# A change to a kernel

A Trainium2 kernel in raw Bass. Each change is traced through the code before it is run; then its result is given, and at the end why.

## The inputs

From the reference program:

~~~python
kernel_name = 'mk_xattn_ffn_d2_seqx_r4_3a98b7'
~~~

The reference program's inputs, by name, type and shape:

~~~text
x: float32 [4, 512, 512]
ctx_2048: float32 [4, 512, 512]
mask_BxS2_bk0: bool [4, 512]
L0_ffn_gate_w: float32 [1408, 512]
L0_ffn_up_w: float32 [1408, 512]
L0_ffn_down_w: float32 [512, 1408]
L0_ffn_gate_s: float32 [1408]
L0_ffn_up_s: float32 [1408]
L0_ffn_down_s: float32 [512]
L1_ffn_w_gate: float32 [2048, 512]
L1_ffn_w_up: float32 [2048, 512]
L1_ffn_w_down: float32 [512, 2048]
~~~

## The kernel

This version passes the check below. Parts that the changes do not touch are left out, as marked.

~~~python
import concourse.bass as bass
from concourse import mybir
from contextlib import ExitStack
T, D, B, S2 = 2048, 512, 4, 512
I0, I1 = 1408, 2048
P = 128
NT = T // P
TPB = NT // B
KD = D // P
C0, C1 = I0 // P, I1 // P
PAIRS = NT // 2
FP8_MAX, ACT_FLOOR, W_FLOOR = 448.0, 1e-4, 1e-6
Q_EPS, LN_EPS = 1e-5, 1e-5
HALF_OFFSET = 1536.0
ROUND_HALF = 2.0 ** 23 + 0x6600
ROUND_E4M3 = 1.5 * 2.0 ** 20
E4M3_LEAST = 2.0 ** -6
EXPONENT = 0x7F800000
MASKED = -1e30
ISQ_D, ISQ_I1 = float(D) ** -0.5, float(I1) ** -0.5
SM_SCALE = float(D) ** -0.5
def fused_blocks(nc, x, ctx_t, ctx_n, mask, gate_t, up_t, down_t, gate_s, up_s, down_s,
# ... lines 23 to 25 left out
    ALU = mybir.AluOpType
    ACT = mybir.ActivationFunctionType
    AX = mybir.AxisListType
    RMAX, RADD = bass.bass_isa.ReduceOp.max, bass.bass_isa.ReduceOp.add
    with ExitStack() as ctx:
        def sb(name, shape, dt=fp32):
            return ctx.enter_context(nc.sbuf_tensor(name, shape, dt))
        def sem(name):
            return ctx.enter_context(nc.semaphore(name))
        X = sb("X", [P, NT, D])
        H512 = sb("H512", [P, KD, D], fp16)
        H128 = sb("H128", [P, P])
        I32 = sb("I32", [P, P])
        I16 = sb("I16", [P, P], fp16)
        mhalf = sb("mhalf", [P, 1])
# ... lines 41 to 46 left out
        us = sb("us", [P, C0])
        ds_bc = sb("ds_bc", [P, D])
        one_bf = sb("one_bf", [1, P], bf16)
        one_f = sb("one_f", [1, P])
        mbias = sb("mbias", [1, B * S2], bf16)
        vrow = sb("vrow", [1, B])
        valid = sb("valid", [P, B])
# ... lines 54 to 57 left out
        thr = sb("thr", [P, 3])
        nthr = sb("nthr", [P, 3])
        cmx = sb("cmx", [P, B, 16])
        cmxa = sb("cmxa", [P, B, 16])
        cinv = sb("cinv", [P, B, 16])
        csd = sb("csd", [P, B, 16])
        KB = 256
        arena = sb("arena", [P, 161 * KB])
        def cut(kb, words, dt=fp32):
            a = arena[:, int(kb * KB):int(kb * KB) + words]
            return a if dt == fp32 else a.bitcast(dt)
# ... lines 69 to 72 left out
        ds_row = cut(158, 512)[0:1, :]
        ctxT = cut(96, 4096).rearrange("p (e k m) -> p e k m", e=2, k=KD)
        wdq = cut(112, 4096).rearrange("p (e k m) -> p e k m", e=2, k=KD)
# ... lines 76 to 103 left out
        HA = [cut(82 + 8 * u, 2048) for u in range(2)]
        HB = cut(98, 2048)
        HC = [cut(106 + 8 * u, 2048) for u in range(2)]
        hT = cut(122, 2048).rearrange("p (c m) -> p c m", c=C1)
        Y = cut(130, 2048)
        yr = cut(138, 2048)
        yrh = yr.bitcast(fp16).rearrange("p (c m t) -> p c m t", m=P, t=2)
        HD = cut(16, 2048)
# ... lines 112 to 123 left out
        ps = ctx.enter_context(nc.psum_tensor("ps", [P, 8, 512], fp32))
        def bank(i):
            return ps[:, i, :]
        def bank4(i):
            return ps[:, i, :].rearrange("p (k m) -> p k m", k=4)
        x_in = [sem(f"x_in{e}") for e in range(B)]
        x0_in = [sem("x_in_tile0"), sem("x_in_tile1")]
        cT0_in = [sem(f"cT_in0_{b}") for b in range(KD)]
        cT_in, const_in, row_in, had_in = [sem(f"cT_in{e}") for e in range(B)], sem("const_in"), sem("row_in"), sem("had_in")
        c_round, c_pround = sem("c_round"), sem("c_pool_round")
        gu_in, dn_in = sem("gate_up_in"), sem("down_in")
        w1a_in = [sem("w1a_in0"), sem("w1a_in1")]
        w1a_done = sem("w1a_done")
        w1_in = [sem("w1_in0"), sem("w1_in1")]
        w1_mark, w1_done = sem("w1_mark"), sem("w1_done")
        prep, ones_r, mask_r, wdq0_r, wdq_r, eye16 = (
            sem(n) for n in ("prep", "ones_ready", "mask_ready", "wdq0_ready", "wdq_ready", "eye16"))
        ds_ps, ds_r, valid_ps, valid_r = sem("ds_ps"), sem("ds_ready"), sem("valid_ps"), sem("valid_ready")
        c_amax0, c_amax, c_all, c_small, c_scaled, c_grid = (
            sem("c_" + n) for n in ("amax0", "amax", "all", "small", "scaled", "grid"))
        st_step, st_rstd = {}, {}
        for g in "abcd":
            st_step[g], st_rstd[g] = sem(g + "_stat"), sem(g + "_rstd")
# ... lines 147 to 152 left out
            sem("c_" + n) for n in ("xn_ready", "transposed", "xT_ready", "scores", "neg_max", "probs", "probs_transposed", "pT_ready", "readout", "norm", "added"))
# ... lines 154 to 159 left out
        x_v = x.rearrange("(t p) d -> p t d", p=P)
        out_v = out.rearrange("(t p) d -> p t d", p=P)
        def tile_of(t, j):
            return t[:, bass.ds(j, 1), :].rearrange("p a d -> p (a d)")
        def wait(eng, s, v):
            if not isinstance(v, int) or v > 0:
                eng.wait_ge(s, v)
        def tiles(eng, body, lead, lag, start=None):
            first = lag + 2 + lag % 2
            end = NT - lead - (NT - lead) % 2
            for k in range(-lead if start is None else start, first):
                body(k, k % 2)
            with eng.Fori(first // 2, end // 2) as pair:
                for u in range(2):
                    body(2 * pair + u, u)
            for k in range(end, NT + lag):
                body(k, k % 2)
        def blocks(t, e):
            return t[:, e, :, :].rearrange("p k (n m) -> p (k n) m", m=P)
        def spread(t, e):
            return t[:, e, :].unsqueeze(2).to_broadcast([P, 16, P])
        def on(j):
            return not isinstance(j, int) or 0 <= j < NT
        block = ctx.enter_context(nc.Block())
        w1_src = [w.rearrange("(k p) i -> p k i", p=P) for w in (wg_t, wu_t)] + [wd_t.rearrange("(c p) n -> p c n", p=P)]
        def w1_chunk(n):
            if n < 8:
                return w1_src[n // 4][:, n % 4, :]
            return w1_src[2][:, 4 * (n - 8):4 * (n - 8) + 4, :]
        @block.sync
        def _(sp):
            for dst, src in ((I32[:, :], eye), (mhalf[:, :], half)):
                sp.dma_start(dst, src).then_inc(const_in, 16)
            def ctx_load(e):
                if e >= 2:
                    sp.wait_ge(wdq0_r if e == 2 else wdq_r, KD if e == 2 else e - 2)
                sp.dma_start(ctxT[:, e % 2, :, :], ctx_t[e].rearrange("(k p) m -> p k m", p=P)).then_inc(cT_in[e], 16)
            def x_load(e):
                sp.dma_start(X[:, TPB * e:TPB * e + TPB, :], x_v[:, TPB * e:TPB * e + TPB, :]).then_inc(x_in[e], 16)
            for t in range(2):
                sp.dma_start(X[:, t, :], x_v[:, t, :]).then_inc(x0_in[t], 16)
            sp.dma_start(ctxT[:, 0, 3, :], ctx_t[0][3 * P:4 * P, :]).then_inc(cT0_in[3], 16)
            sp.dma_start(X[:, 2:4, :], x_v[:, 2:4, :]).then_inc(x_in[0], 16)
            for dst, src in ((gs[:, :], gate_s), (us[:, :], up_s), (ds_row[:, :], down_s), (cut(156, 512).bitcast(i32)[0:1, :], mask)):
                sp.dma_start(dst, src).then_inc(row_in, 16)
            sp.wait_ge(gu_in, 32)
            ctx_load(1)
            x_load(1)
            for dst, src in ((H128[:, :], had128), (H512[:, :, :], had512.rearrange("(k p) m -> p k m", p=P))):
                sp.dma_start(dst, src).then_inc(had_in, 16)
            x_load(2)
            x_load(3)
            def w1a_load(k):
                if k >= 2:
                    sp.wait_ge(w1a_done, 3 * (k - 1))
                for i in range(2):
                    sp.dma_start(w1a[k % 2][:, i, :], w1_src[i][:, k // 4, D * (k % 4):D * (k % 4) + D]).then_inc(w1a_in[k % 2], 16)
                sp.dma_start(w1a[k % 2][:, 2, :], w1_src[2][:, k, :]).then_inc(w1a_in[k % 2], 16)
            for k in range(NT):
                if k == 2:
                    ctx_load(2)
                elif k == 8:
                    ctx_load(3)
                w1a_load(k)
            sp.wait_ge(mask_r, 2)
            sp.wait_ge(ds_ps, 1)
            sp.wait_ge(a_add, NT)
            for e in range(B):
                if e:
                    sp.wait_ge(ctx2_in, 32 * e)
                for t, src in enumerate((ctx_t, ctx_n)):
                    sp.dma_start(ctxs[:, B - 1 - e, t, :, :], src[e].rearrange("(k p) m -> p k m", p=P)).then_inc(ctx2_in, 16)
            sp.wait_ge(w1a_done, 3 * NT)
            sp.wait_ge(b_add, NT)
            for n in range(12):
                if n >= 2:
                    sp.wait_ge(w1_done, n - 1)
                sp.dma_start(w1raw[n % 2], w1_chunk(n)).then_inc(w1_in[n % 2], 16)
            for j in range(NT):
                sp.wait_ge(d_add, j + 1)
                sp.dma_start(out_v[:, j, :], X[:, j, :]).then_inc(out_done, 16)
            sp.wait_ge(out_done, 16 * NT)
        @block.gpsimd
        def _(pool):
            def root(g, j, u):
                r = room[g]
                pool.wait_ge(st_step[g], 4 * j + 4)
                nc.gpsimd.tensor_tensor(rstd[r][:, u, :], ve[r][:, u, :], mhalf[:, :], ALU.pow).then_inc(st_rstd[g], 1)
            def maxima(e):
                if e == 0:
                    pool.wait_ge(c_amax0, KD)
                else:
                    pool.wait_ge(c_amax, e)
                nc.gpsimd.partition_all_reduce(cmxa[:, e, :], cmx[:, e, :], P, RMAX).then_inc(c_all, 1)
            def context_add(e, b):
                pool.wait_ge(c_grid, 8 * e + 2 * b + 2)
                nc.gpsimd.tensor_tensor(wdq[:, e % 2, b, :], wdq[:, e % 2, b, :], ctxT[:, e % 2, b, :], ALU.add).then_inc(c_pround, 1)
            def context_subtract(e, b):
                pool.wait_ge(c_pround, 8 * (e - 1) + b + 1)
                nc.gpsimd.tensor_tensor(wdq[:, e % 2, b, :], wdq[:, e % 2, b, :], ctxT[:, e % 2, b, :], ALU.subtract).then_inc(c_pround, 1)
            def context_back(e, b):
                pool.wait_ge(c_pround, 8 * (e - 1) + 4 + b + 1)
                part = wdq[:, e % 2, b, :].rearrange("p (n m) -> p n m", m=P)
                last = nc.gpsimd.tensor_tensor(part, part, spread(csd, e)[:, 4 * b:4 * b + 4, :], ALU.mult)
                if b == KD - 1:
                    last.then_inc(wdq_r, 1)
            pool.wait_ge(const_in, 32)
            root("a", 0, 0)
            root("a", 1, 1)
            maxima(0)
            for dst, src, done in ((gW, gate_t.rearrange("(k p) i -> p k i", p=P), gu_in),
                                   (uW, up_t.rearrange("(k p) i -> p k i", p=P), gu_in),
                                   (dW, down_t.rearrange("(c p) n -> p c n", p=P), dn_in)):
                pool.dma_start(dst, src).then_inc(done, 16)
            root("a", 2, 0)
            root("b", 0, 0)
            root("b", 1, 1)
            for g in range(PAIRS - 1):
                n0, n1, e = 2 * g + 2, 2 * g + 3, g // 2 + 1
                ahead = g % 2 == 0 and e < B
                root("a", n1, 1)
                if ahead:
                    maxima(e)
                    context_add(e, 0)
                    context_add(e, 1)
                root("b", n0, 0)
                if ahead:
                    context_add(e, 2)
                    context_add(e, 3)
                    for b in range(3):
                        context_subtract(e, b)
                root("b", n1, 1)
                if n0 + 2 < NT:
                    root("a", n0 + 2, 0)
                if ahead:
                    context_subtract(e, 3)
                    for b in range(KD):
                        context_back(e, b)
            pool.wait_ge(prep, 1)
            nc.gpsimd.partition_all_reduce(wtot[:, :], wsum[:, :], P, RADD).then_inc(prep, 1)
            tiles(pool, lambda k, u: on(k) and root("c", k, u), 0, 0)
            def pool_stages(j, u):
                pool.wait_ge(d_bf0, 2 * j + 2)
                for s, (src, dst) in enumerate(((HB, HA[u]), (HA[u], HD), (HD, HC[u]))):
                    if s:
                        pool.wait_ge(d_bfp, 6 * j + 2 * s)
                    else:
                        wait(pool, d_bfp, 6 * j)
                    if s == 2:
                        wait(pool, d_htp, 4 * j - 4)
# ... lines 310 to 312 left out
            def d_body(k, u):
                if on(k + 2):
                    root("d", k + 2, u)
                if on(k - 1):
                    pool_stages(k - 1, 1 - u)
            tiles(pool, d_body, 2, 1)
        def half_bank(i):
            return ps[:, i, :].bitcast(fp16).rearrange("p (c m) -> p c m", c=8)
        qT_bank = ps[:, 4, 0:256].bitcast(fp16).rearrange("p (k m) -> p k m", k=KD)
        @block.scalar
        def _(act):
            def context_scaled(e, b):
                act.wait_ge(c_small, 2 * e + 2)
                if b == 0:
                    wait(act, a_mm, 4 * e - 4)
                for n in range(4):
                    last = nc.scalar.activation(wdq[:, e % 2, b, n * P:n * P + P], ctxT[:, e % 2, b, n * P:n * P + P], ACT.Copy,
                                                scale=cinv[:, e, 4 * b + n:4 * b + n + 1])
                last.then_inc(c_scaled, 1)
            def first_context_back(b):
                act.wait_ge(c_round, 2 * b + 2)
                for n in range(4):
                    last = nc.scalar.activation(wdq[:, 0, b, n * P:n * P + P], wdq[:, 0, b, n * P:n * P + P], ACT.Copy,
                                                scale=csd[:, 0, 4 * b + n:4 * b + n + 1])
                last.then_inc(wdq0_r, 1)
            def a_scale(j):
                u = j % 2
                act.wait_ge(a_smalls, 3 * j + 3)
                wait(act, a_round, 4 * j - 4)
                for b in range(KD):
                    nc.scalar.activation(a_v[u][:, b * P:b * P + P], a_xn[u][:, b * P:b * P + P], ACT.Copy,
                                         scale=a_sm[:, u, 2, b:b + 1]).then_inc(a_v_r, 1)
            def a_back(j):
                u = j % 2
                act.wait_ge(a_round, 4 * j + 4)
                wait(act, a_tp, j - 1)
                for b in range(KD):
                    nc.scalar.activation(a_xdq[u][:, b * P:b * P + P], a_q[u][:, b * P:b * P + P], ACT.Copy,
                                         scale=a_sm[:, u, 1, b:b + 1]).then_inc(a_xdq_r, 1)
            def a_evac(j):
                act.wait_ge(a_tp, j + 1)
                wait(act, a_mm, j - 1)
                nc.scalar.activation(a_xT[j % 2], bank4(4), ACT.Copy).then_inc(a_xT_r, 1)
# ... lines 356 to 362 left out
            def b_evac(j):
                at = j % 4 * P
                act.wait_ge(b_tp, j + 1)
                wait(act, b_gu, C0 * (j // 2 - 1))
                nc.scalar.activation(xhT[:, :, at:at + P], bank4(2 + j % 2), ACT.Copy).then_inc(b_xh_r, 1)
            def b_silu(g, c):
                n = C0 * g + c
                act.wait_ge(b_gu, n + 1)
                wait(act, b_h_r, n - 1)
                nc.scalar.activation(b_sil[n % 2], bank(n % 2)[:, 0:2 * P], ACT.Silu, scale=gs[:, c:c + 1]).then_inc(b_sil_r, 1)
            def b_high(g, c):
                n, at = C0 * g + c, g % 2 * 2 * P
                act.wait_ge(b_h_r, n + 1)
                if c == 0:
                    wait(act, b_dn, 2 * g - 2)
                nc.scalar.activation(hh[:, c, at:at + 2 * P], b_h[n % 2], ACT.Copy).then_inc(b_hh_r, 1)
            def b_group(g):
                n0, n1, more = 2 * g + 2, 2 * g + 3, g + 1 < PAIRS
                e = g // 2 + 1
                ahead = g % 2 == 0 and e < B
                sums = (0, 0, 3, 5, 8, 10, 13, 16)
                for c in range(C0):
                    b_silu(g, c)
                    if c >= 1:
                        b_high(g, c - 1)
                    if more:
                        if c == 2:
                            a_back(n0)
                        if c == 4:
                            a_evac(n0)
                            a_scale(n1)
                        if c == 7:
                            a_back(n1)
                        if c == 8:
                            a_evac(n1)
                        if ahead and c in (5, 6):
                            context_scaled(e, 2 * c - 10)
                            context_scaled(e, 2 * c - 9)
                        if c in (0, 6, 9):
                            k = sums[g] + (0, 6, 9).index(c)
                            if k < sums[g + 1]:
                                weight_sums(k)
                    elif c == 6:
                        act.wait_ge(valid_ps, 1)
                        nc.scalar.activation(valid[:, :], bank(2)[:, 0:B], ACT.Copy).then_inc(valid_r, 1)
                b_high(g, C0 - 1)
                if more:
                    if n0 + 2 < NT:
                        a_scale(n0 + 2)
                    b_evac(n0)
                    b_evac(n1)
            for b in range(KD - 1):
                act.dma_start(ctxT[:, 0, b, :], ctx_t[0][b * P:b * P + P, :]).then_inc(cT0_in[b], 16)
            context_scaled(0, 0)
            context_scaled(0, 1)
# ... lines 418 to 437 left out
            def c_body(k, u):
                w = 1 - u
                if on(k + 1):
                    act.wait_ge(c_tp, k + 2)
                    wait(act, c_sc, k)
                    nc.scalar.activation(c_xT[w], bank4(w), ACT.Copy).then_inc(c_xT_r, 1)
                if on(k - 1):
                    act.wait_ge(c_ptp, k)
                    wait(act, c_ro, k - 2)
                    nc.scalar.activation(c_pT[w], bank4(4 + w), ACT.Copy).then_inc(c_pT_r, 1)
                if on(k):
                    act.wait_ge(c_neg, 2 * k + 2)
                    wait(act, c_ptp, k - 1)
                    wait(act, c_norm, 2 * k - 2)
                    nc.scalar.activation(c_p[u], bank(2 + u), ACT.Exp, bias=c_sm[:, u, 1:2], scale=SM_SCALE,
                                         accum_out=c_sm[:, u, 2:3]).then_inc(c_p_r, 1)
            tiles(act, c_body, 1, 1)
            def d_silu(k, u, n):
                i = 4 * k + n
                act.wait_ge(d_gu, i + 1)
                wait(act, d_h_r, i - 1)
                nc.scalar.activation(d_sil[n % 2], bank(2 * (n % 2)), ACT.Silu, scale=f_sm[:, u, 4:5]).then_inc(d_sil_r, 1)
# ... lines 460 to 520 left out
        def _(dve):
            V = nc.vector
# ... lines 523 to 532 left out
            def norm(g, j, u, dst, ready):
                r = room[g]
                dve.wait_ge(st_rstd[g], j + 1)
                V.tensor_scalar(dst, tile_of(X, j), mv[r][:, u, 0:1], rstd[r][:, u, :], ALU.subtract, ALU.mult).then_inc(ready, 1)
            def first_context_max(b):
                dve.wait_ge(cT0_in[b], 16)
                V.tensor_reduce(cmx[:, 0, 4 * b:4 * b + 4], ctxT[:, 0, b, :].rearrange("p (n m) -> p n m", m=P), AX.X, ALU.max,
                                apply_absolute_value=True).then_inc(c_amax0, 1)
            def context_max(e):
                dve.wait_ge(cT_in[e], 16)
                V.tensor_reduce(cmx[:, e, :], blocks(ctxT, e % 2), AX.X, ALU.max, apply_absolute_value=True).then_inc(c_amax, 1)
            def context_scales(e):
                dve.wait_ge(c_all, e + 1)
                V.tensor_scalar(csd[:, e, :], cmxa[:, e, :], W_FLOOR, 1.0 / FP8_MAX, ALU.max, ALU.mult).then_inc(c_small, 1)
                dve.wait_ge(c_small, 2 * e + 1)
                V.reciprocal(cinv[:, e, :], csd[:, e, :]).then_inc(c_small, 1)
            def context_grid(e, b):
                w, grid = wdq[:, e % 2, b, :], ctxT[:, e % 2, b, :]
                dve.wait_ge(c_scaled, 4 * e + b + 1)
                V.tensor_scalar(grid.bitcast(i32), w.bitcast(i32), EXPONENT, None, ALU.bitwise_and).then_inc(c_grid, 1)
                dve.wait_ge(c_grid, 8 * e + 2 * b + 1)
                V.tensor_scalar(grid, grid, E4M3_LEAST, ROUND_E4M3, ALU.max, ALU.mult).then_inc(c_grid, 1)
            def first_context_rounding(b):
                w, grid = wdq[:, 0, b, :], ctxT[:, 0, b, :]
                dve.wait_ge(c_grid, 2 * b + 2)
                V.tensor_tensor(w, w, grid, ALU.add).then_inc(c_round, 1)
                dve.wait_ge(c_round, 2 * b + 1)
                V.tensor_tensor(w, w, grid, ALU.subtract).then_inc(c_round, 1)
            def a_stats(j):
                if j < 2:
                    dve.wait_ge(x0_in[j], 16)
                else:
                    dve.wait_ge(x_in[j // 4], 16)
                stats("a", j, j % 2)
            def a_norm(j):
                u = j % 2
                wait(dve, a_v_r, 4 * j - 4)
                wait(dve, a_xdq_r, 4 * j - 4)
                norm("a", j, u, a_xn[u], a_xn_r)
                n = 3 * j
                a, back, to8 = (a_sm[:, u, i, :] for i in range(3))
                dve.wait_ge(a_xn_r, j + 1)
                V.tensor_reduce(a, a_xn[u].rearrange("p (b m) -> p b m", m=P), AX.X, ALU.max,
                                apply_absolute_value=True).then_inc(a_smalls, 1)
                dve.wait_ge(a_smalls, n + 1)
                V.tensor_scalar(back, a, ACT_FLOOR, 1.0 / FP8_MAX, ALU.max, ALU.mult).then_inc(a_smalls, 1)
                dve.wait_ge(a_smalls, n + 2)
                V.reciprocal(to8, back).then_inc(a_smalls, 1)
            def a_rounding(j):
                u, n = j % 2, 4 * j
                dve.wait_ge(a_v_r, 4 * j + 4)
                wait(dve, a_round, n)
                V.tensor_scalar(a_pow.bitcast(i32), a_v[u].bitcast(i32), EXPONENT, None, ALU.bitwise_and).then_inc(a_round, 1)
                dve.wait_ge(a_round, n + 1)
                V.tensor_scalar(a_grid, a_pow, E4M3_LEAST, ROUND_E4M3, ALU.max, ALU.mult).then_inc(a_round, 1)
                dve.wait_ge(a_round, n + 2)
                V.tensor_tensor(a_t, a_v[u], a_grid, ALU.add).then_inc(a_round, 1)
                dve.wait_ge(a_round, n + 3)
                wait(dve, a_xdq_r, 4 * j - 4)
                V.tensor_tensor(a_q[u], a_t, a_grid, ALU.subtract).then_inc(a_round, 1)
            def a_residual(j):
                dve.wait_ge(a_mm, j + 1)
                V.tensor_tensor(tile_of(X, j), tile_of(X, j), bank(5), ALU.add).then_inc(a_add, 1)
            def b_stats(j):
                dve.wait_ge(a_add, j + 1)
                stats("b", j, j % 2)
            def b_norm(j):
                wait(dve, b_tp, j - 3)
                norm("b", j, j % 2, b_xn[j % 4], b_xn_r)
            def b_low(j):
                at = j % 4 * P
                dve.wait_ge(b_xh_r, j + 1)
                V.tensor_tensor(xlT[:, :, at:at + P], bank4(2 + j % 2), xhT[:, :, at:at + P], ALU.subtract).then_inc(b_xl_r, 1)
            V.memset(one_f[:, :], 1.0).then_inc(ones_r, 1)
            V.memset(one_bf[:, :], 1.0).then_inc(ones_r, 1)
            dve.wait_ge(const_in, 32)
            V.tensor_copy(I16[:, :], I32[:, :]).then_inc(eye16, 1)
            a_stats(0)
            a_stats(1)
            for b in (3, 0, 1, 2):
                first_context_max(b)
            a_norm(0)
            context_scales(0)
            a_norm(1)
            context_grid(0, 0)
            first_context_rounding(0)
            a_rounding(0)
            for b in range(1, 3):
                context_grid(0, b)
                first_context_rounding(b)
            a_rounding(1)
            context_grid(0, 3)
            first_context_rounding(3)
            a_stats(2)
            a_norm(2)
            a_residual(0)
# ... lines 629 to 635 left out
            def mask_rows():
                dve.wait_ge(row_in, 64)
                V.tensor_reduce(vrow[:, :], mrow[:, :].rearrange("p (e m) -> p e m", e=B), AX.X, ALU.max).then_inc(mask_r, 1)
                V.tensor_scalar(mbias[:, :], mrow[:, :], 1.0, -MASKED, ALU.subtract, ALU.mult).then_inc(mask_r, 1)
            def weight_scales():
                dve.wait_ge(w1a_done, 3 * NT)
                V.tensor_reduce(wsum[:, :], wabs[:, :, :], AX.X, ALU.add).then_inc(prep, 1)
                dve.wait_ge(prep, 2)
                V.tensor_scalar(wscale[:, :], wtot[:, :], 1.0 / (D * I1), Q_EPS, ALU.mult, ALU.max).then_inc(prep, 1)
                dve.wait_ge(prep, 3)
                V.tensor_scalar(thr[:, :], wscale[:, :], 0.5, None, ALU.mult).then_inc(prep, 1)
                V.tensor_scalar(nthr[:, :], wscale[:, :], -0.5, None, ALU.mult).then_inc(prep, 1)
# ... lines 648 to 653 left out
            def h_low(g, c):
                n, at = C0 * g + c, g % 2 * 2 * P
                dve.wait_ge(b_hh_r, n + 1)
                if c == 0:
                    wait(dve, b_dn, 2 * g - 2)
                V.tensor_tensor(hl[:, c, at:at + 2 * P], b_h[n % 2], hh[:, c, at:at + 2 * P], ALU.subtract).then_inc(b_hl_r, 1)
# ... lines 660 to 666 left out
            def b_down(j):
                t = j % 4
                dve.wait_ge(b_dn, j + 1)
                wait(dve, b_add, j - 1)
                V.tensor_tensor(b_tmp[t % 2], bank(6 + t % 2), ds_bc[:, :], ALU.mult).then_inc(b_scaled, 1)
                dve.wait_ge(b_scaled, j + 1)
                V.tensor_tensor(tile_of(X, j), tile_of(X, j), b_tmp[t % 2], ALU.add).then_inc(b_add, 1)
            def b_group(g):
                n0, n1, more = 2 * g + 2, 2 * g + 3, g + 1 < PAIRS
                e = g // 2 + 1
                ahead = g % 2 == 0 and e < B
                for c in range(C0):
                    if c == 0 and g:
                        b_down(2 * g - 1)
                    b_hidden(g, c)
                    if c >= 1:
                        h_low(g, c - 1)
                    if more:
                        if c == 0:
                            a_rounding(n0)
                        if c == 2:
                            a_stats(n1)
                        if c == 3:
                            a_norm(n1)
                        if c == 4 and ahead:
                            context_max(e)
                        if c == 5:
                            if ahead:
                                context_scales(e)
                            a_rounding(n1)
                        if c == 6:
                            if ahead:
                                context_grid(e, 0)
                                context_grid(e, 1)
                            elif g == 5:
                                mask_rows()
                        if c == 7:
                            a_residual(n0)
                            b_stats(n0)
                        if c == 8 and ahead:
                            context_grid(e, 2)
                            context_grid(e, 3)
                        if c == 9:
                            b_norm(n0)
                    elif c == 2:
                        weight_scales()
                h_low(g, C0 - 1)
                if more:
                    if n0 + 2 < NT:
                        a_stats(n0 + 2)
                    a_residual(n1)
                    b_stats(n1)
                    if n0 + 2 < NT:
                        a_norm(n0 + 2)
                    b_norm(n1)
                    if g == 0:
                        dve.wait_ge(ds_r, 1)
                    b_down(2 * g)
                    b_low(n0)
                    b_low(n1)
            for g in range(PAIRS):
                b_group(g)
            def c_body(k, u):
                w = 1 - u
                if on(k + 2):
                    stats("c", k + 2, u)
                if on(k - 1):
                    dve.wait_ge(c_p_r, k)
                    wait(dve, c_add, k - 2)
                    V.reciprocal(c_sm[:, w, 3:4], c_sm[:, w, 2:3]).then_inc(c_norm, 1)
                    e = (k - 1) // 4
                    dve.wait_ge(c_norm, 2 * k - 1)
                    V.tensor_tensor(c_sm[:, w, 4:5], c_sm[:, w, 3:4], valid[:, bass.ds(e, 1)], ALU.mult).then_inc(c_norm, 1)
                if on(k + 2):
                    wait(dve, c_tp, k + 1)
                    norm("c", k + 2, u, c_xn[u], c_xn_r)
                if not isinstance(k, int) or 2 <= k < 14:
                    round_weights(k - 2, u, (k - 2) // 4)
                if on(k):
                    dve.wait_ge(c_sc, k + 1)
                    wait(dve, c_p_r, k - 1)
                    V.tensor_reduce(c_sm[:, u, 0:1], bank(2 + u), AX.X, ALU.max, negate=True).then_inc(c_neg, 1)
                    dve.wait_ge(c_neg, 2 * k + 1)
                    V.tensor_scalar(c_sm[:, u, 1:2], c_sm[:, u, 0:1], SM_SCALE, None, ALU.mult).then_inc(c_neg, 1)
                if on(k - 1):
                    dve.wait_ge(c_norm, 2 * k)
                    dve.wait_ge(c_ro, k)
                    V.scalar_tensor_tensor(tile_of(X, k - 1), bank(6 + w), c_sm[:, w, 4:5], tile_of(X, k - 1),
                                           ALU.mult, ALU.add).then_inc(c_add, 1)
# ... lines 756 to 847 left out
        def _(pe):
            M = nc.tensor.matmul
            def transposes(dst, src, eye_sb, done):
                for b in range(KD):
                    last = nc.tensor.transpose(dst[:, b, :], src[:, b * P:b * P + P], eye_sb)
                last.then_inc(done, 1)
            def a_turn(j):
                pe.wait_ge(a_xdq_r, 4 * j + 4)
                wait(pe, a_xT_r, j)
                transposes(bank4(4), a_xdq[j % 2], I32[:, :], a_tp)
            def a_product(j):
                e, u = j // 4, j % 2
                pe.wait_ge(a_xT_r, j + 1)
                wait(pe, a_add, j)
                wait(pe, wdq_r, e)
                for b in range(KD):
                    if e == 0:
                        pe.wait_ge(wdq0_r, b + 1)
                    last = M(bank(5), a_xT[u][:, b, :], wdq[:, e % 2, b, :], start=(b == 0), stop=(b == KD - 1))
                last.then_inc(a_mm, 1)
            def b_turn(j):
                pe.wait_ge(b_xn_r, j + 1)
                wait(pe, b_xl_r, j - 1)
                transposes(bank4(2 + j % 2), b_xn[j % 4], I32[:, :], b_tp)
            def gate_up_b(g, c):
                n, at = C0 * g + c, g % 2 * 2 * P
                wait(pe, b_h_r, n - 1)
                for i, W in enumerate((gW, uW)):
                    for b in range(KD):
                        for part in (xhT, xlT):
                            last = M(bank(n % 2)[:, 2 * P * i:2 * P * i + 2 * P], W[:, b, c * P:c * P + P], part[:, b, at:at + 2 * P],
                                     start=(b == 0 and part is xhT), stop=(b == KD - 1 and part is xlT))
                last.then_inc(b_gu, 1)
            def b_down(j):
                g, at = j // 2, j % 4 * P
                wait(pe, b_scaled, j - 1)
                for c in range(C0):
                    if j % 2 == 0:
                        pe.wait_ge(b_hl_r, C0 * g + c + 1)
                    for part in (hh, hl):
                        last = M(bank(6 + j % 2), part[:, c, at:at + P], dW[:, c, :],
                                 start=(c == 0 and part is hh), stop=(c == C0 - 1 and part is hl))
                last.then_inc(b_dn, 1)
            def b_group(g):
                n0, n1, more = 2 * g + 2, 2 * g + 3, g + 1 < PAIRS
                pe.wait_ge(b_xl_r, 2 * g + 2)
                for c in range(C0):
                    gate_up_b(g, c)
                    if more:
                        if c == 4:
                            a_turn(n0)
                        if c == 6:
                            a_product(n0)
                        if c == 8:
                            a_turn(n1)
                        if c == 10:
                            a_product(n1)
                    elif c == 4:
                        pe.wait_ge(mask_r, 2)
                        M(bank(2)[:, 0:B], one_f[:, :], vrow[:, :], start=True, stop=True).then_inc(valid_ps, 1)
                if g == 0:
                    pe.wait_ge(dn_in, 16)
                    pe.wait_ge(ds_r, 1)
                b_down(2 * g)
                if more:
                    b_turn(n0)
                    b_turn(n1)
                else:
                    c_body(-1, 1)
                b_down(2 * g + 1)
            def c_body(k, u):
                w = 1 - u
                if on(k + 1):
                    pe.wait_ge(c_xn_r, k + 2)
                    wait(pe, c_xT_r, k)
                    transposes(bank4(w), c_xn[w], I32[:, :], c_tp)
                if on(k - 1):
                    pe.wait_ge(c_p_r, k)
                    wait(pe, c_pT_r, k - 2)
                    transposes(bank4(4 + w), c_p[w], I32[:, :], c_ptp)
                if on(k):
                    e = k // 4
                    pe.wait_ge(ctx2_in, 32 * e + 32)
                    pe.wait_ge(c_xT_r, k + 1)
                    wait(pe, c_p_r, k - 1)
                    M(bank(2 + u), one_bf[:, :], mbias[:, bass.ds(S2 * e, S2)], start=True, stop=False)
                    for b in range(KD):
                        last = M(bank(2 + u), c_xT[u][:, b, :],
                                 ctxs[:, bass.ds(B - 1 - e, 1), 0, b, :].rearrange("p a m -> p (a m)"), start=False, stop=(b == KD - 1))
                    last.then_inc(c_sc, 1)
                if on(k - 1):
                    e = (k - 1) // 4
                    pe.wait_ge(c_pT_r, k)
                    wait(pe, c_add, k - 2)
                    for b in range(KD):
                        last = M(bank(6 + w), c_pT[w][:, b, :],
                                 ctxs[:, bass.ds(B - 1 - e, 1), 1, b, :].rearrange("p a m -> p (a m)"), start=(b == 0), stop=(b == KD - 1))
                    last.then_inc(c_ro, 1)
            pe.wait_ge(const_in, 32)
            a_turn(0)
            a_product(0)
            pe.wait_ge(ones_r, 2)
            pe.wait_ge(row_in, 64)
            M(bank(7), one_f[:, :], ds_row[:, :], start=True, stop=True).then_inc(ds_ps, 1)
            a_turn(1)
            a_product(1)
            b_turn(0)
            b_turn(1)
            pe.wait_ge(gu_in, 32)
            for g in range(PAIRS):
                b_group(g)
            pe.wait_ge(b_scaled, NT)
            pe.wait_ge(valid_r, 1)
            tiles(pe, c_body, 1, 1, 0)
# ... lines 962 to 1048 left out
def kernel(x, ctx_2048, mask_BxS2_bk0, L0_ffn_gate_w, L0_ffn_up_w, L0_ffn_down_w, L0_ffn_gate_s, L0_ffn_up_s,
# ... lines 1050 to 1076 left out
    args = [nc.dram_tensor(f"in_{n}", a.shape, mybir.dt.from_np(a.dtype), kind="ExternalInput").ap() for n, a in arrays.items()]
    out = nc.dram_tensor("out_x", (T, D), mybir.dt.float32, kind="ExternalOutput").ap()
# ... lines 1079 to 1082 left out
~~~

## The check

Each version is built for the chip and then run in the instruction-level simulator with its race detector on. The run must end, and the outputs must be finite and agree with the reference within bounds. A version can fail by a data race, a semaphore race, a deadlock, NaN or inf, wrong values, a read of memory that it has not written, or a refusal by the build. The simulator fills memory that was never written with NaN and refuses most reads of bytes that still belong to an earlier tile.

## Change 1, to the kernel above

~~~diff
--- before.py
+++ after.py
@@ -47,7 +47,8 @@
         us = sb("us", [P, C0])
         ds_bc = sb("ds_bc", [P, D])
         one_bf = sb("one_bf", [1, P], bf16)
-        one_f = sb("one_f", [1, P])
+        ones = sb("ones", [16, P])
+        one_f = ones[0:1, :]
         mbias = sb("mbias", [1, B * S2], bf16)
         vrow = sb("vrow", [1, B])
         valid = sb("valid", [P, B])
@@ -58,7 +59,8 @@
         thr = sb("thr", [P, 3])
         nthr = sb("nthr", [P, 3])
         cmx = sb("cmx", [P, B, 16])
-        cmxa = sb("cmxa", [P, B, 16])
+        cmx_top = sb("cmx_top", [16, B])
+        cmx_diag = sb("cmx_diag", [16, B, 16])
         cinv = sb("cinv", [P, B, 16])
         csd = sb("csd", [P, B, 16])
         KB = 256
@@ -136,11 +138,11 @@
         w1a_done = sem("w1a_done")
         w1_in = [sem("w1_in0"), sem("w1_in1")]
         w1_mark, w1_done = sem("w1_mark"), sem("w1_done")
-        prep, ones_r, mask_r, wdq0_r, wdq_r, eye16 = (
-            sem(n) for n in ("prep", "ones_ready", "mask_ready", "wdq0_ready", "wdq_ready", "eye16"))
+        prep, ones_r, mask_r, wdq_r, eye16 = (
+            sem(n) for n in ("prep", "ones_ready", "mask_ready", "wdq_ready", "eye16"))
         ds_ps, ds_r, valid_ps, valid_r = sem("ds_ps"), sem("ds_ready"), sem("valid_ps"), sem("valid_ready")
-        c_amax0, c_amax, c_all, c_small, c_scaled, c_grid = (
-            sem("c_" + n) for n in ("amax0", "amax", "all", "small", "scaled", "grid"))
+        c_amax0, c_amax, c_turned, c_top, c_all, c_small, c_scaled, c_grid = (
+            sem("c_" + n) for n in ("amax0", "amax", "max_turned", "max_top", "all", "small", "scaled", "grid"))
         st_step, st_rstd = {}, {}
         for g in "abcd":
             st_step[g], st_rstd[g] = sem(g + "_stat"), sem(g + "_rstd")
@@ -188,16 +190,16 @@
             return w1_src[2][:, 4 * (n - 8):4 * (n - 8) + 4, :]
         @block.sync
         def _(sp):
-            for dst, src in ((I32[:, :], eye), (mhalf[:, :], half)):
-                sp.dma_start(dst, src).then_inc(const_in, 16)
             def ctx_load(e):
                 if e >= 2:
-                    sp.wait_ge(wdq0_r if e == 2 else wdq_r, KD if e == 2 else e - 2)
+                    sp.wait_ge(wdq_r, KD * (e - 1))
                 sp.dma_start(ctxT[:, e % 2, :, :], ctx_t[e].rearrange("(k p) m -> p k m", p=P)).then_inc(cT_in[e], 16)
             def x_load(e):
                 sp.dma_start(X[:, TPB * e:TPB * e + TPB, :], x_v[:, TPB * e:TPB * e + TPB, :]).then_inc(x_in[e], 16)
-            for t in range(2):
-                sp.dma_start(X[:, t, :], x_v[:, t, :]).then_inc(x0_in[t], 16)
+            sp.dma_start(X[:, 0, :], x_v[:, 0, :]).then_inc(x0_in[0], 16)
+            for dst, src in ((mhalf[:, :], half), (I32[:, :], eye)):
+                sp.dma_start(dst, src).then_inc(const_in, 16)
+            sp.dma_start(X[:, 1, :], x_v[:, 1, :]).then_inc(x0_in[1], 16)
             sp.dma_start(ctxT[:, 0, 3, :], ctx_t[0][3 * P:4 * P, :]).then_inc(cT0_in[3], 16)
             sp.dma_start(X[:, 2:4, :], x_v[:, 2:4, :]).then_inc(x_in[0], 16)
             for dst, src in ((gs[:, :], gate_s), (us[:, :], up_s), (ds_row[:, :], down_s), (cut(156, 512).bitcast(i32)[0:1, :], mask)):
@@ -245,56 +247,48 @@
                 r = room[g]
                 pool.wait_ge(st_step[g], 4 * j + 4)
                 nc.gpsimd.tensor_tensor(rstd[r][:, u, :], ve[r][:, u, :], mhalf[:, :], ALU.pow).then_inc(st_rstd[g], 1)
-            def maxima(e):
-                if e == 0:
-                    pool.wait_ge(c_amax0, KD)
-                else:
-                    pool.wait_ge(c_amax, e)
-                nc.gpsimd.partition_all_reduce(cmxa[:, e, :], cmx[:, e, :], P, RMAX).then_inc(c_all, 1)
             def context_add(e, b):
                 pool.wait_ge(c_grid, 8 * e + 2 * b + 2)
                 nc.gpsimd.tensor_tensor(wdq[:, e % 2, b, :], wdq[:, e % 2, b, :], ctxT[:, e % 2, b, :], ALU.add).then_inc(c_pround, 1)
-            def context_subtract(e, b):
-                pool.wait_ge(c_pround, 8 * (e - 1) + b + 1)
+            def context_subtract(e, b, n):
+                pool.wait_ge(c_pround, n)
                 nc.gpsimd.tensor_tensor(wdq[:, e % 2, b, :], wdq[:, e % 2, b, :], ctxT[:, e % 2, b, :], ALU.subtract).then_inc(c_pround, 1)
             def context_back(e, b):
-                pool.wait_ge(c_pround, 8 * (e - 1) + 4 + b + 1)
+                if b < 2:
+                    pool.wait_ge(c_round, 4 * e + 2 + 2 * b)
+                else:
+                    pool.wait_ge(c_pround, 4 * e + b - 1)
                 part = wdq[:, e % 2, b, :].rearrange("p (n m) -> p n m", m=P)
-                last = nc.gpsimd.tensor_tensor(part, part, spread(csd, e)[:, 4 * b:4 * b + 4, :], ALU.mult)
-                if b == KD - 1:
-                    last.then_inc(wdq_r, 1)
+                nc.gpsimd.tensor_tensor(part, part, spread(csd, e)[:, 4 * b:4 * b + 4, :], ALU.mult).then_inc(wdq_r, 1)
             pool.wait_ge(const_in, 32)
             root("a", 0, 0)
             root("a", 1, 1)
-            maxima(0)
             for dst, src, done in ((gW, gate_t.rearrange("(k p) i -> p k i", p=P), gu_in),
                                    (uW, up_t.rearrange("(k p) i -> p k i", p=P), gu_in),
                                    (dW, down_t.rearrange("(c p) n -> p c n", p=P), dn_in)):
                 pool.dma_start(dst, src).then_inc(done, 16)
+            context_add(0, 1)
+            context_subtract(0, 1, 1)
             root("a", 2, 0)
             root("b", 0, 0)
             root("b", 1, 1)
             for g in range(PAIRS - 1):
                 n0, n1, e = 2 * g + 2, 2 * g + 3, g // 2 + 1
-                ahead = g % 2 == 0 and e < B
                 root("a", n1, 1)
-                if ahead:
-                    maxima(e)
-                    context_add(e, 0)
-                    context_add(e, 1)
+                if g % 2 == 1 and e < B:
+                    context_back(e, 0)
+                    context_back(e, 1)
+                    context_back(e, 2)
+                    context_back(e, 3)
                 root("b", n0, 0)
-                if ahead:
-                    context_add(e, 2)
-                    context_add(e, 3)
-                    for b in range(3):
-                        context_subtract(e, b)
                 root("b", n1, 1)
                 if n0 + 2 < NT:
                     root("a", n0 + 2, 0)
-                if ahead:
-                    context_subtract(e, 3)
-                    for b in range(KD):
-                        context_back(e, b)
+                if g % 2 == 0 and e < B:
+                    context_add(e, 2)
+                    context_subtract(e, 2, 4 * e - 1)
+                    context_add(e, 3)
+                    context_subtract(e, 3, 4 * e + 1)
             pool.wait_ge(prep, 1)
             nc.gpsimd.partition_all_reduce(wtot[:, :], wsum[:, :], P, RADD).then_inc(prep, 1)
             tiles(pool, lambda k, u: on(k) and root("c", k, u), 0, 0)
@@ -330,11 +324,14 @@
                                                 scale=cinv[:, e, 4 * b + n:4 * b + n + 1])
                 last.then_inc(c_scaled, 1)
             def first_context_back(b):
-                act.wait_ge(c_round, 2 * b + 2)
+                if b == 1:
+                    act.wait_ge(c_pround, 2)
+                else:
+                    act.wait_ge(c_round, 2 * b + 2 if b == 0 else 2 * b)
                 for n in range(4):
                     last = nc.scalar.activation(wdq[:, 0, b, n * P:n * P + P], wdq[:, 0, b, n * P:n * P + P], ACT.Copy,
                                                 scale=csd[:, 0, 4 * b + n:4 * b + n + 1])
-                last.then_inc(wdq0_r, 1)
+                last.then_inc(wdq_r, 1)
             def a_scale(j):
                 u = j % 2
                 act.wait_ge(a_smalls, 3 * j + 3)
@@ -395,9 +392,6 @@
                             a_back(n1)
                         if c == 8:
                             a_evac(n1)
-                        if ahead and c in (5, 6):
-                            context_scaled(e, 2 * c - 10)
-                            context_scaled(e, 2 * c - 9)
                         if c in (0, 6, 9):
                             k = sums[g] + (0, 6, 9).index(c)
                             if k < sums[g + 1]:
@@ -407,6 +401,9 @@
                         nc.scalar.activation(valid[:, :], bank(2)[:, 0:B], ACT.Copy).then_inc(valid_r, 1)
                 b_high(g, C0 - 1)
                 if more:
+                    if ahead:
+                        for b in range(KD):
+                            context_scaled(e, b)
                     if n0 + 2 < NT:
                         a_scale(n0 + 2)
                     b_evac(n0)
@@ -541,9 +538,14 @@
             def context_max(e):
                 dve.wait_ge(cT_in[e], 16)
                 V.tensor_reduce(cmx[:, e, :], blocks(ctxT, e % 2), AX.X, ALU.max, apply_absolute_value=True).then_inc(c_amax, 1)
+            def context_top(e):
+                dve.wait_ge(c_turned, e + 1)
+                V.tensor_reduce(cmx_top[:, e:e + 1], ps[0:16, 2, 0:P], AX.X, ALU.max).then_inc(c_top, 1)
+                dve.wait_ge(c_top, 2 * e + 1)
+                V.tensor_scalar(cmx_diag[:, e, :], I32[0:16, 0:16], cmx_top[:, e:e + 1], None, ALU.mult).then_inc(c_top, 1)
             def context_scales(e):
                 dve.wait_ge(c_all, e + 1)
-                V.tensor_scalar(csd[:, e, :], cmxa[:, e, :], W_FLOOR, 1.0 / FP8_MAX, ALU.max, ALU.mult).then_inc(c_small, 1)
+                V.tensor_scalar(csd[:, e, :], ps[:, 2, 256:272], W_FLOOR, 1.0 / FP8_MAX, ALU.max, ALU.mult).then_inc(c_small, 1)
                 dve.wait_ge(c_small, 2 * e + 1)
                 V.reciprocal(cinv[:, e, :], csd[:, e, :]).then_inc(c_small, 1)
             def context_grid(e, b):
@@ -552,11 +554,11 @@
                 V.tensor_scalar(grid.bitcast(i32), w.bitcast(i32), EXPONENT, None, ALU.bitwise_and).then_inc(c_grid, 1)
                 dve.wait_ge(c_grid, 8 * e + 2 * b + 1)
                 V.tensor_scalar(grid, grid, E4M3_LEAST, ROUND_E4M3, ALU.max, ALU.mult).then_inc(c_grid, 1)
-            def first_context_rounding(b):
-                w, grid = wdq[:, 0, b, :], ctxT[:, 0, b, :]
-                dve.wait_ge(c_grid, 2 * b + 2)
+            def context_rounding(e, b, n):
+                w, grid = wdq[:, e % 2, b, :], ctxT[:, e % 2, b, :]
+                dve.wait_ge(c_grid, 8 * e + 2 * b + 2)
                 V.tensor_tensor(w, w, grid, ALU.add).then_inc(c_round, 1)
-                dve.wait_ge(c_round, 2 * b + 1)
+                dve.wait_ge(c_round, n + 1)
                 V.tensor_tensor(w, w, grid, ALU.subtract).then_inc(c_round, 1)
             def a_stats(j):
                 if j < 2:
@@ -603,7 +605,7 @@
                 at = j % 4 * P
                 dve.wait_ge(b_xh_r, j + 1)
                 V.tensor_tensor(xlT[:, :, at:at + P], bank4(2 + j % 2), xhT[:, :, at:at + P], ALU.subtract).then_inc(b_xl_r, 1)
-            V.memset(one_f[:, :], 1.0).then_inc(ones_r, 1)
+            V.memset(ones[:, :], 1.0).then_inc(ones_r, 1)
             V.memset(one_bf[:, :], 1.0).then_inc(ones_r, 1)
             dve.wait_ge(const_in, 32)
             V.tensor_copy(I16[:, :], I32[:, :]).then_inc(eye16, 1)
@@ -611,18 +613,19 @@
             a_stats(1)
             for b in (3, 0, 1, 2):
                 first_context_max(b)
+            context_top(0)
             a_norm(0)
             context_scales(0)
             a_norm(1)
             context_grid(0, 0)
-            first_context_rounding(0)
+            context_grid(0, 1)
+            context_rounding(0, 0, 0)
             a_rounding(0)
-            for b in range(1, 3):
-                context_grid(0, b)
-                first_context_rounding(b)
+            context_grid(0, 2)
+            context_rounding(0, 2, 2)
             a_rounding(1)
             context_grid(0, 3)
-            first_context_rounding(3)
+            context_rounding(0, 3, 4)
             a_stats(2)
             a_norm(2)
             a_residual(0)
@@ -688,42 +691,43 @@
                             a_stats(n1)
                         if c == 3:
                             a_norm(n1)
-                        if c == 4 and ahead:
-                            context_max(e)
                         if c == 5:
-                            if ahead:
-                                context_scales(e)
                             a_rounding(n1)
-                        if c == 6:
-                            if ahead:
-                                context_grid(e, 0)
-                                context_grid(e, 1)
-                            elif g == 5:
-                                mask_rows()
                         if c == 7:
                             a_residual(n0)
                             b_stats(n0)
-                        if c == 8 and ahead:
-                            context_grid(e, 2)
-                            context_grid(e, 3)
                         if c == 9:
                             b_norm(n0)
+                        if ahead:
+                            if c == 4:
+                                context_max(e)
+                            if c == 8:
+                                context_top(e)
+                            if c == 10:
+                                context_scales(e)
+                        elif e < B and c in (1, 4):
+                            context_rounding(e, c // 3, 4 * e + 2 + 2 * (c // 3) - 2)
+                        elif g == 6 and c == 6:
+                            mask_rows()
                     elif c == 2:
                         weight_scales()
                 h_low(g, C0 - 1)
                 if more:
-                    if n0 + 2 < NT:
-                        a_stats(n0 + 2)
                     a_residual(n1)
                     b_stats(n1)
                     if n0 + 2 < NT:
+                        a_stats(n0 + 2)
+                    b_norm(n1)
+                    if n0 + 2 < NT:
                         a_norm(n0 + 2)
-                    b_norm(n1)
                     if g == 0:
                         dve.wait_ge(ds_r, 1)
+                    b_low(n0)
                     b_down(2 * g)
-                    b_low(n0)
                     b_low(n1)
+                    if ahead:
+                        for b in (2, 3, 0, 1):
+                            context_grid(e, b)
             for g in range(PAIRS):
                 b_group(g)
             def c_body(k, u):
@@ -859,15 +863,25 @@
                 e, u = j // 4, j % 2
                 pe.wait_ge(a_xT_r, j + 1)
                 wait(pe, a_add, j)
-                wait(pe, wdq_r, e)
                 for b in range(KD):
-                    if e == 0:
-                        pe.wait_ge(wdq0_r, b + 1)
+                    if e == 0 or j % 4 == 0:
+                        pe.wait_ge(wdq_r, KD * e + b + 1)
                     last = M(bank(5), a_xT[u][:, b, :], wdq[:, e % 2, b, :], start=(b == 0), stop=(b == KD - 1))
                 last.then_inc(a_mm, 1)
+            def max_turn(e):
+                if e == 0:
+                    pe.wait_ge(c_amax0, KD)
+                else:
+                    pe.wait_ge(c_amax, e)
+                nc.tensor.transpose(ps[0:16, 2, 0:P], cmx[:, e, :], I32[:, :]).then_inc(c_turned, 1)
+            def max_spread(e):
+                pe.wait_ge(c_top, 2 * e + 2)
+                M(ps[:, 2, 256:272], ones[:, :], cmx_diag[:, e, :], start=True, stop=True).then_inc(c_all, 1)
             def b_turn(j):
                 pe.wait_ge(b_xn_r, j + 1)
                 wait(pe, b_xl_r, j - 1)
+                if j % 2 == 0:
+                    pe.wait_ge(c_small, 2 * min(j // 4, B - 1) + 2)
                 transposes(bank4(2 + j % 2), b_xn[j % 4], I32[:, :], b_tp)
             def gate_up_b(g, c):
                 n, at = C0 * g + c, g % 2 * 2 * P
@@ -890,6 +904,8 @@
                 last.then_inc(b_dn, 1)
             def b_group(g):
                 n0, n1, more = 2 * g + 2, 2 * g + 3, g + 1 < PAIRS
+                e = g // 2 + 1
+                ahead = g % 2 == 0 and e < B
                 pe.wait_ge(b_xl_r, 2 * g + 2)
                 for c in range(C0):
                     gate_up_b(g, c)
@@ -902,9 +918,13 @@
                             a_turn(n1)
                         if c == 10:
                             a_product(n1)
+                        if ahead and c == 6:
+                            max_turn(e)
+                        if ahead and c == 9:
+                            max_spread(e)
                     elif c == 4:
                         pe.wait_ge(mask_r, 2)
-                        M(bank(2)[:, 0:B], one_f[:, :], vrow[:, :], start=True, stop=True).then_inc(valid_ps, 1)
+                        M(bank(2)[:, 0:B], one_f, vrow[:, :], start=True, stop=True).then_inc(valid_ps, 1)
                 if g == 0:
                     pe.wait_ge(dn_in, 16)
                     pe.wait_ge(ds_r, 1)
@@ -944,12 +964,14 @@
                                  ctxs[:, bass.ds(B - 1 - e, 1), 1, b, :].rearrange("p a m -> p (a m)"), start=(b == 0), stop=(b == KD - 1))
                     last.then_inc(c_ro, 1)
             pe.wait_ge(const_in, 32)
+            max_turn(0)
+            pe.wait_ge(ones_r, 2)
+            max_spread(0)
+            pe.wait_ge(row_in, 64)
+            M(bank(7), one_f, ds_row[:, :], start=True, stop=True).then_inc(ds_ps, 1)
             a_turn(0)
+            a_turn(1)
             a_product(0)
-            pe.wait_ge(ones_r, 2)
-            pe.wait_ge(row_in, 64)
-            M(bank(7), one_f[:, :], ds_row[:, :], start=True, stop=True).then_inc(ds_ps, 1)
-            a_turn(1)
             a_product(1)
             b_turn(0)
             b_turn(1)
~~~

### Trace

1. Diff, hunk by hunk.
 - Allocation: `one_f` becomes row 0 of `ones` [16,128]; `cmxa` goes; `cmx_top` [16,4] and `cmx_diag` [16,4,16] come.
 - Semaphores: `wdq0_r` goes; `c_turned` and `c_top` come.
 - SP: load order changes; `ctx_load` waits `wdq_r >= KD*(e-1)`.
 - Pool: `maxima` goes; add, subtract and back get new counts and places; `wdq_r` rises once per b.
 - ACT: `first_context_back` gets new waits and increments `wdq_r`; `context_scaled` for e>=1 moves after the c loop.
 - DVE: `context_top` is new; `context_scales` reads bank 2, columns 256:272; `context_rounding(e,b,n)` is new; the prologue and `b_group` are reordered; at the end of an ahead group the grids run as `for b in (2, 3, 0, 1)`.
 - PE: `max_turn` and `max_spread` use bank 2; `a_product` and `b_turn` get new waits; the prologue is reordered.

2. New operands. `max_turn` transposes cmx[:, e, :] ([128,16]) with I32 into ps[0:16,2,0:128], fp32, 512 bytes of one bank. `max_spread` contracts 16 partitions: ones [16,128] against cmx_diag [16,16], giving [128,16] at columns 256:272. Both read SBUF and write PSUM. With all-ones weights and a diagonal rhs, each output column is one block's maximum on every partition. `context_top` has one PSUM input, then SBUF operands starting at partition 0. `V.memset(ones[:, :], 1.0)` writes all 16 rows, and `ones_r >= 2` precedes `max_spread(0)`. These are legal and written first.

3. Does bank 2 collide? In group 0, PE enters after `b_xl_r >= 2`, so `b_low(0)` has finished with the bank. `max_turn(1)` (c==6) waits `c_amax >= 1`; `context_top(1)` waits `c_turned >= 2`; `max_spread(1)` waits `c_top >= 4`; `context_scales(1)` waits `c_all >= 2`. Then `b_turn(2)` waits only `c_small >= 2*min(0,3)+2 = 2`, which does not cover scales(1). However, `b_down(0)` stands before it on PE and waits `b_hl_r >= 11`, raised by `h_low(0,10)`. On DVE that follows `dve.wait_ge(c_small, 2*e+1)`, here 3, which follows the bank read. The indirect chain closes it.

4. Prologue on DVE. Grids run 0,1,2,3 and each gives two increments. Grid b=0: `c_grid` 0→1, wait 1, →2. b=1: →3, wait 3, →4. b=2: →5, wait 5, →6. b=3: →7, wait 7, →8. Rounding (0,0,0): `c_round` →1, wait 1, →2; (0,2,2): →3, wait 3, →4; (0,3,4): →5, wait 5, →6. Pool's `context_add(0,1)` waits `c_grid >= 4`, then its subtract waits `c_pround >= 1`, ending at 2. `first_context_back` waits c_round 2, c_pround 2, c_round 4 and c_round 6 for b=0..3. All match.

5. Can the prologue stick? DVE's `context_top(0)` needs `c_turned >= 1`; PE issues `max_turn(0)` right after `const_in >= 32` and `c_amax0 >= 4`, and the four maxima precede it on DVE. PE's early `row_in >= 64` depends on SP loads without blocking waits ahead. `a_turn(1)` before `a_product(0)` needs `a_xT_r >= 1`, from `a_evac(0)`, whose a_mm wait is skipped. ACT lines 418-437 are left out, so their exact order is not confirmed; both printed `context_scaled(0,0)` and `(0,1)` come first, enough for c_grid 4.

6. Group 0, middle. DVE c==4 runs `context_max(1)` on ctxT slot 1, loaded by `ctx_load(1)` after `gu_in`. c==8 `context_top(1)` needs PE c==6, and PE there needs only earlier DVE hiddens. c==10 `context_scales(1)` needs PE c==9, which needs c_top 4 from DVE c==8. `c_small` reaches 4, so ACT's `context_scaled(1, 0..3)` raise `c_scaled` to 8. Nothing loops.

7. Group 0, tail of DVE. `b_norm(3)` and `a_norm(4)` need Pool roots b3 and a4; both stand in Pool ahead of `context_add(1,2)`, and their stats are already issued. `b_low(2)` needs `b_turn(2)` and `b_evac(2)`, reached since ACT's `context_scaled` passes. `b_down(0)` is free on DVE because PE's `b_down(0)` precedes the turns. DVE therefore arrives at the new grid loop.

8. Grid loop at e=1, order 2,3,0,1. The helper is unchanged: `.then_inc(c_grid, 1)`, then `dve.wait_ge(c_grid, 8 * e + 2 * b + 1)`. On entry c_grid is 8. For b=2 the wait `c_scaled >= 7` passes, the mask op raises c_grid to 9, and the next wait asks for 8+4+1 = 13. Who could supply 10 to 13? Only `context_grid` increments `c_grid` in the printed code, and it runs on DVE, now blocked. The helper's constants assume ascending b. The later calls (b=3, 0, 1) sit behind the wait in the same in-order stream. Pool does not help: `context_add(1,2)` itself waits `c_grid >= 14`. DVE stops for ever; PE and ACT then run dry in group 1 waiting for DVE.

9. Beyond the stop: in group 1, `context_rounding(1,0,4)` would wait `c_round >= 5` with the count already 6 before its add, so its subtract would not wait for the add's write of w. The Trainium skill's VectorE page says the DRAIN does not protect a same-engine read-after-write. For b=1, n=6 waits 7 where c_round is already 8. `context_back(1,0)` waits 6, also too low. This is a real race, but DVE issues it only after step 8's wait.

10. Remaining places. `wdq_r`: ACT supplies 1..4 and Pool 5..8 only in group 1, after `root("a",5,1)`, hence after PE's tile-3 product; no mixing there. `ctx_load(2)` waits 4, after all slot-0 reads. Bodies such as `stats` and `b_hidden` are left out.

11. Weighing. Two faults stand: the self-wait of 13 at count 9, and the short c_round waits one group later. The first holds on every schedule and is met first, so the forecast is a hang with DVE at the end of group 0.

Verdict before the run: it deadlocks (chance of passing: 2 in 100).

### Result

The version deadlocked.

~~~text
DeadlockException: Deadlock detected!
simulate(): machine quiescent with 62 timeline(s) still parked — deadlock:
  core 0 I-235: parked on SemWait { wait: SyncWait { sync_type: semaphore, id: 144, ant_name: Some("c_grid"), wait_mode: sem_ge_imm, wait_value: Some(14), wait_reg: None }, receive_overhead_ns: 35 }
  core 0 I-2377: parked on SemWait { wait: SyncWait { sync_type: semaphore, id: 144, ant_name: Some("c_grid"), wait_mode: sem_ge_imm, wait_value: Some(13), wait_reg: None }, receive_overhead_ns: 7 }
[cut]
~~~

## Trying a fix

Step 8 found it: I-2377 parks on `c_grid` 13, the b=2 self-wait; I-235 on 14, Pool's `context_add(1, 2)`. Every `c_grid` wait assumes ascending b, so the loop line changes. Step 9's `c_round` waits are two short in rounding and `context_back`; both need raising.

~~~diff
--- before.py
+++ after.py
@@ -256,5 +256,5 @@
             def context_back(e, b):
                 if b < 2:
-                    pool.wait_ge(c_round, 4 * e + 2 + 2 * b)
+                    pool.wait_ge(c_round, 4 * e + 4 + 2 * b)
                 else:
                     pool.wait_ge(c_pround, 4 * e + b - 1)
@@ -707,5 +707,5 @@
                                 context_scales(e)
                         elif e < B and c in (1, 4):
-                            context_rounding(e, c // 3, 4 * e + 2 + 2 * (c // 3) - 2)
+                            context_rounding(e, c // 3, 4 * e + 2 + 2 * (c // 3))
                         elif g == 6 and c == 6:
                             mask_rows()
@@ -727,5 +727,5 @@
                     b_low(n1)
                     if ahead:
-                        for b in (2, 3, 0, 1):
+                        for b in range(KD):
                             context_grid(e, b)
             for g in range(PAIRS):
~~~

Ascending grids reach 9, 11, 13 and 15 exactly at their self-waits. Rounding for e=1 starts at count 6 and waits 7 and 9; Pool waits 8 and 10, all supplied by c==4 of group 1, before PE's tile-4 product needs `wdq_r`. The raised waits add no cycle in the printed code. The risk is a later fault in groups the failing run never reached, or in left-out lines. Chance of passing: 82 in 100.

The patched version passed the check.

The run confirms the count arithmetic; no chip ran it. The loop edit cures the hang but gives up the change's 2, 3, 0, 1 order: Pool's parts 2 and 3 are now gridded last. The two `c_round` edits restore needed order, though no run tested them alone. One place to mend: `b_turn` at j = 2, 6 and 10 waits `c_small` one context short, held only by the `b_hl_r` waits in `b_down(2 * g)`.

## Why change 1 failed

A count whose remaining increments all lie behind the wait, in the same in-order stream, cannot arrive. The rule comes from the code and the message. Before the change `context_grid` ran only in ascending b. DVE rounded only context 0, with waits of 2b+1 that matched that order; Pool rounded the later contexts under its own `c_pround` waits. A chip would hang too, because the semaphore arithmetic is the same there.

The trace in hindsight. The forecast of a hang was right, and step 8 decided it.

Step 6 is false in "PE there needs only earlier DVE hiddens": `a_product(2)` stands before `max_turn(1)` and also waits `a_xT_r` 3, `a_add` 2 and `wdq_r` up to 4. The hang reported is elsewhere.

Step 9's second fault recounts correctly, but how the checker would report it was not run: the failing version stopped before it, and the patched version raises those waits. Step 5 left part of the ACT order open (left-out lines).

To carry over. When calls to a helper that waits on absolute semaphore counts are reordered, recount each wait in the new order, and check that every increment it needs lies ahead of the wait in its own stream, or in another stream that does not itself depend on anything behind the wait.
